# A change to a kernel

A Trainium2 kernel in raw Bass. Each change is traced through the code before it is run; then its result is given, and at the end why.

## The inputs

From the reference program:

~~~python
kernel_name = 'mk_gnn_preln_d4_gnn_r32_41b06c'
~~~

The reference program's inputs, by name, type and shape:

~~~text
x: float32 [3125, 96]
src: int32 [103125]
dst: int32 [103125]
edge_attr_64: float32 [103125, 64]
edge_weight: float32 [103125]
L1_gnn_W_e: float32 [256, 96]
L1_gnn_b_e: float32 [96]
L1_gnn_W_n: float32 [256, 96]
L1_gnn_b_n: float32 [96]
L2_gnn_W1: float32 [96, 96]
L2_gnn_b1: float32 [96]
L2_gnn_W2: float32 [96, 96]
L2_gnn_b2: float32 [96]
L2_gnn_gn1_w: float32 [96]
L2_gnn_gn1_b: float32 [96]
L2_gnn_gn1_a: float32 [96]
L2_gnn_gn2_w: float32 [96]
L2_gnn_gn2_b: float32 [96]
L2_gnn_gn2_a: float32 [96]
L3_gnn_W1: float32 [96, 96]
L3_gnn_b1: float32 [96]
L3_gnn_W2: float32 [96, 96]
L3_gnn_b2: float32 [96]
~~~

## The kernel

This version passes the check below. Parts that the changes do not touch are left out, as marked.

~~~python
from contextlib import ExitStack
import concourse.bass as bass
from concourse import mybir
F32, F16, BF16 = mybir.dt.float32, mybir.dt.float16, mybir.dt.bfloat16
I32, I16 = mybir.dt.int32, mybir.dt.int16
ALU = mybir.AluOpType
ACT = mybir.ActivationFunctionType
AX = mybir.AxisListType
P = 128
N, D, E, DE = 3125, 96, 103125, 64
NT = -(-N // P)
NP = NT * P
LAST = N - (NT - 1) * P
ET = 896
EG = ET // P
WIN = 8
NW = NP // WIN
WPT = P // WIN
WC = WIN * NT
CH = 4
SE = 6
NO_NODE = 4000
QG = 5
TCLAMP = -(-E // P)
ETC = TCLAMP + 16
K_STEPS, ALPHA, BETA = 10, 0.1, 0.9
THETA = BETA ** K_STEPS + ALPHA * sum(BETA ** i for i in range(K_STEPS))
LN_EPS = 1e-5
USCALE = 64.0
RING = 5
EVAC0 = 7
LOSCALE = 2048.0
class Scope:
    def __init__(self, nc, ctx, stage):
        self.nc, self.ctx, self.stage = nc, ctx, stage
    def sb(self, name, shape, dt):
        return self.ctx.enter_context(self.nc.sbuf_tensor(f"{self.stage}_{name}", shape, dt))
    def ps(self, name, shape, dt=F32):
        return self.ctx.enter_context(self.nc.psum_tensor(f"{self.stage}_{name}", shape, dt))
    def sem(self, name):
        return self.ctx.enter_context(self.nc.semaphore(f"{self.stage}_{name}"))
class Chain:
    def __init__(self, eng, sem):
        self.eng, self.sem, self.n = eng, sem, 0
    def __call__(self, ins):
        self.n += 1
        ins.then_inc(self.sem, 1)
        self.eng.wait_ge(self.sem, self.n)
def edge_ranges(nc, src_cols, dst_cols, dst_rows, w_cols, tab_d, row_d, key, smod, wpart):
    with ExitStack() as ctx:
        m = Scope(nc, ctx, "ranges")
        srcI = m.sb("srcI", [P, ETC], I32)
        dstI = m.sb("dstI", [P, ETC], I32)
        rowsI = m.sb("rowsI", [P, EG, P], I32)
        rows16 = m.sb("rows16", [P, EG, P], I16)
        weight = m.sb("weight", [P, ETC], F32)
        least = m.sb("least", [P, EG], F32)
        most = m.sb("most", [P, EG], F32)
        rowno = m.sb("rowno", [P, P], F32)
        colno = m.sb("colno", [P, P], F32)
        ident = m.sb("ident", [P, P], F32)
        ones = m.sb("ones", [P, P], F32)
        spread = m.sb("spread", [P, 2, EG, P], F32)
        up = m.sb("up", [P, ET], F32)
        down = m.sb("down", [P, ET], F32)
        low = m.sb("low", [P, QG], F32)
        high = m.sb("high", [P, QG], F32)
        below = m.sb("below", [P, ET], F32)
        touch = m.sb("touch", [P, ET], F32)
        tileI = rowsI[:, :, :].rearrange("p c e -> p (c e)")[:, 0:ETC]
        left = spread[:, 0, :, :].rearrange("p c e -> p (c e)")[:, 0:ETC]
        r1 = m.sb("r1", [P, QG], F32)
        r2 = m.sb("r2", [P, QG], F32)
        bounds = m.sb("bounds", [P, QG, 2], F32)
        boundsI = m.sb("boundsI", [P, QG, 2], I16)
        bc = m.ps("bc", [P, 4, 512])
        s_in = [m.sem(f"edges_loaded{i}") for i in range(4)]
        s_iota = m.sem("iotas_made")
        s_diag = m.sem("diagonals_made")
        s_bc = m.sem("bounds_broadcast")
        s_r16 = m.sem("small_targets_made")
        s_bounds = m.sem("bounds_made")
        s_tab = m.sem("bounds_stored")
        s_v = m.sem("ranges_dve_chain")
        block = ctx.enter_context(nc.Block())
        @block.sync
        def _(sp):
            sp.dma_start(rowsI[:, :, :], dst_rows.rearrange("(c p) e -> p c e", p=P)).then_inc(s_in[0], 16)
            sp.dma_start(srcI[:, :], src_cols).then_inc(s_in[1], 16)
            sp.dma_start(dstI[:, :], dst_cols).then_inc(s_in[2], 16)
            sp.dma_start(weight[:, :], w_cols).then_inc(s_in[3], 16)
            sp.wait_ge(s_r16, 1)
            sp.dma_start(row_d.rearrange("o (c p e) -> p (o c) e", p=P, e=P), rows16[:, :, :]).then_inc(s_tab, 16)
            sp.wait_ge(s_bounds, 1)
            sp.dma_start(tab_d.rearrange("(q p) b -> p q b", p=P), boundsI[:, :, :]).then_inc(s_tab, 16)
            sp.wait_ge(s_tab, 32)
        @block.gpsimd
        def _(pool):
            nc.gpsimd.iota(colno[:, :], pattern=[[1, P]], base=0, channel_multiplier=0,
                           allow_small_or_imprecise_dtypes=True).then_inc(s_iota, 1)
            nc.gpsimd.iota(rowno[:, :], pattern=[[0, P]], base=0, channel_multiplier=1,
                           allow_small_or_imprecise_dtypes=True).then_inc(s_iota, 1)
            nc.gpsimd.iota(up[:, :], pattern=[[1, ET]], base=1, channel_multiplier=0,
                           allow_small_or_imprecise_dtypes=True).then_inc(s_iota, 1)
            nc.gpsimd.iota(down[:, :], pattern=[[-1, ET]], base=ET, channel_multiplier=0,
                           allow_small_or_imprecise_dtypes=True).then_inc(s_iota, 1)
            nc.gpsimd.iota(low[:, 0:QG - 1], pattern=[[WIN * P, QG - 1]], base=0, channel_multiplier=WIN,
                           allow_small_or_imprecise_dtypes=True).then_inc(s_iota, 1)
            nc.gpsimd.iota(high[:, 0:QG - 1], pattern=[[WIN * P, QG - 1]], base=WIN, channel_multiplier=WIN,
                           allow_small_or_imprecise_dtypes=True).then_inc(s_iota, 1)
            nc.gpsimd.iota(low[:, QG - 1:QG], pattern=[[0, 1]], base=0, channel_multiplier=P,
                           allow_small_or_imprecise_dtypes=True).then_inc(s_iota, 1)
            nc.gpsimd.iota(high[:, QG - 1:QG], pattern=[[0, 1]], base=P, channel_multiplier=P,
                           allow_small_or_imprecise_dtypes=True).then_inc(s_iota, 1)
        @block.tensor
        def _(pe):
            for b in range(2):
                pe.wait_ge(s_diag, b + 1)
                flat = spread[:, b, :, :].rearrange("p c e -> p (c e)")
                for h in range(2):
                    pe.matmul(bc[:, 2 * b + h, 0:ET // 2], ones[:, :], flat[:, h * ET // 2:(h + 1) * ET // 2],
                              start=True, stop=True).then_inc(s_bc, 1)
        @block.vector
        def _(dve):
            do = Chain(dve, s_v)
            dve.wait_ge(s_iota, 8)
            do(nc.vector.tensor_tensor(ident[:, :], rowno[:, :], colno[:, :], ALU.is_equal))
            do(nc.vector.memset(ones[:, :], 1.0))
            dve.wait_ge(s_in[0], 16)
            do(nc.vector.tensor_reduce(least[:, :], rowsI[:, :, :], AX.X, ALU.min))
            nc.vector.tensor_tensor(spread[:, 0, :, :], ident[:, :].unsqueeze(1).to_broadcast([P, EG, P]),
                                    least[:, :].unsqueeze(2).to_broadcast([P, EG, P]), ALU.mult).then_inc(s_diag, 1)
            do(nc.vector.tensor_reduce(most[:, :], rowsI[:, :, :], AX.X, ALU.max))
            nc.vector.tensor_tensor(spread[:, 1, :, :], ident[:, :].unsqueeze(1).to_broadcast([P, EG, P]),
                                    most[:, :].unsqueeze(2).to_broadcast([P, EG, P]), ALU.mult).then_inc(s_diag, 1)
            do(nc.vector.tensor_copy(rows16[:, :, :], rowsI[:, :, :]))
            dve.sem_inc(s_r16, 1)
            dve.wait_ge(s_bc, 4)
            for q in range(QG):
                for h in range(2):
                    cols = slice(h * ET // 2, (h + 1) * ET // 2)
                    do(nc.vector.tensor_scalar(below[:, cols], bc[:, h, 0:ET // 2], high[:, q:q + 1], None,
                                               ALU.is_lt))
                    do(nc.vector.scalar_tensor_tensor(touch[:, cols], bc[:, 2 + h, 0:ET // 2], low[:, q:q + 1],
                                                      below[:, cols], ALU.is_ge, ALU.mult))
                do(nc.vector.tensor_tensor(below[:, :], touch[:, :], down[:, :], ALU.mult))
                do(nc.vector.tensor_reduce(r1[:, q:q + 1], below[:, :], AX.X, ALU.max))
                do(nc.vector.tensor_tensor(touch[:, :], touch[:, :], up[:, :], ALU.mult))
                do(nc.vector.tensor_reduce(r2[:, q:q + 1], touch[:, :], AX.X, ALU.max))
            do(nc.vector.tensor_scalar(bounds[:, :, 0], r1[:, :], -1.0, float(ET), ALU.mult, ALU.add))
            do(nc.vector.tensor_scalar(bounds[:, :, 0], bounds[:, :, 0], float(TCLAMP), None, ALU.min))
            do(nc.vector.scalar_tensor_tensor(bounds[:, :, 1], bounds[:, :, 0], 1.0, r2[:, :], ALU.add, ALU.max))
            nc.vector.tensor_copy(boundsI[:, :, :], bounds[:, :, :]).then_inc(s_bounds, 1)
            dve.wait_ge(s_in[1], 16)
            dve.wait_ge(s_in[2], 16)
            do(nc.vector.tensor_scalar(tileI, srcI[:, :], 7, None, ALU.logical_shift_right))
            do(nc.vector.tensor_scalar(srcI[:, :], srcI[:, :], P - 1, None, ALU.bitwise_and))
            do(nc.vector.scalar_tensor_tensor(key[:, :], dstI[:, :], float(NT), tileI, ALU.mult, ALU.add))
            do(nc.vector.tensor_copy(smod[:, :], srcI[:, :]))
            dve.wait_ge(s_in[3], 16)
            do(nc.vector.tensor_copy(wpart[:, 0, :], weight[:, :]))
            do(nc.vector.tensor_tensor(left, weight[:, :], wpart[:, 0, :], ALU.subtract))
            do(nc.vector.tensor_copy(wpart[:, 1, :], left))
            do(nc.vector.tensor_tensor(left, left, wpart[:, 1, :], ALU.subtract))
            do(nc.vector.tensor_copy(wpart[:, 2, :], left))
# ... lines 166 to 172 stand in the diff
        ident = m.sb("ident16", [P, P], F16)
        kw = m.sb("kw", [P, 3, CH], F16)
        M = m.sb("M", [P, 3, WC, CH], BF16)
        S = m.sb("S", [P, 3, 4, P, CH], BF16)
        Cblk = m.sb("Cblk", [P, NT, P], F16)
        Wblk = m.sb("Wblk", [P, NT, P], F32)
        rowh = Cblk[:, 0, :]
        win = m.ps("win", [P, 4, 512])
        tp = m.ps("tp", [P, 4, 8, P], F16)
        s_const = m.sem("constants_made")
        s_tab = m.sem("table_loaded")
        s_key = m.sem("window_keys")
        s_hot = m.sem("source_onehots")
        s_made = m.sem("operands_made")
        s_built = m.sem("window_built")
        s_evac = m.sem("window_out")
        s_xkey = m.sem("more_keys")
        s_xhot = m.sem("more_source_onehots")
        s_xmade = m.sem("more_operands_made")
        s_xused = m.sem("more_operands_used")
        s_tp = m.sem("tile_transposed")
        s_ct = m.sem("transposed_out")
# ... lines 195 to 206 stand in the diff
            for k in range(NT):
                nc.gpsimd.iota(colsM[:, k * WIN:(k + 1) * WIN, :], pattern=[[NT, WIN], [0, CH]], base=k,
                               channel_multiplier=0, **small).then_inc(s_const, 1)
            nc.gpsimd.iota(colsS[:, :, :], pattern=[[1, P], [0, CH]], base=0, channel_multiplier=0,
                           **small).then_inc(s_const, 1)
            nc.gpsimd.iota(wbase[:, :], pattern=[[WC, NW]], base=0, channel_multiplier=0,
                           **small).then_inc(s_const, 1)
            nc.gpsimd.iota(rowh, pattern=[[0, P]], base=0, channel_multiplier=1,
# ... lines 215 to 221 stand in the diff
                             Cblk[:, :, :].rearrange("p k d -> p (k d)")).then_inc(s_cst, 16)
                sp.dma_start(W_d[bass.ds(j, 1), :, :].rearrange("o p c -> p (o c)"),
                             Wblk[:, :, :].rearrange("p k d -> p (k d)")).then_inc(s_wst, 16)
            sp.wait_ge(s_cst, 16 * NT + 1)
            sp.wait_ge(s_wst, 16 * NT + 1)
        @block.vector
        def _(dve):
            dve.wait_ge(s_const, NT + 3)
            nc.vector.tensor_tensor(ident[:, :], rowh, colsS[:, :, 0], ALU.is_equal).then_inc(s_const, 1)
            dve.wait_ge(s_tab, 16)
            def operands(slot, w, t, keys, hots, made, n):
                nc.vector.tensor_scalar(kw[:, slot, :], key[:, bass.ds(t, CH)], wbase[:, bass.ds(w, 1)], 1000.0,
                                        ALU.subtract, ALU.min).then_inc(keys, 1)
                nc.vector.tensor_tensor(S[:, slot, 0, :, :], colsS[:, :, :],
                                        smod[:, bass.ds(t, CH)].unsqueeze(1).to_broadcast([P, P, CH]),
                                        ALU.is_equal).then_inc(hots, 1)
                dve.wait_ge(keys, n)
                nc.vector.tensor_tensor(M[:, slot, :, :], colsM[:, :, :],
                                        kw[:, slot, :].unsqueeze(1).to_broadcast([P, WC, CH]), ALU.is_equal)
                dve.wait_ge(hots, n)
                nc.vector.tensor_tensor(
                    S[:, slot, 1:4, :, :], S[:, slot, 0, :, :].unsqueeze(1).to_broadcast([P, 3, P, CH]),
# ... lines 244 to 256 stand in the diff
                        with dve.Fori(t + CH, end, CH) as tx:
                            dve.wait_ge(s_xused, dve.snap(more) + 1)
                            dve.reg_add(more, more, 1)
                            operands(2, w0 + b, tx, s_xkey, s_xhot, s_xmade, dve.snap(more))
        @block.tensor
        def _(pe):
            pe.sem_inc(s_built, 2)
            pe.sem_inc(s_xused, 1)
            pe.sem_inc(s_evac, EVAC0)
            pe.sem_inc(s_ct, 4)
            pe.sem_inc(s_cst, 1)
            pe.sem_inc(s_wst, 1)
            pe.wait_ge(s_tab, 16)
            pe.wait_ge(s_const, NT + 4)
            def products(slot, bank, tiles, first):
                for u in tiles:
                    for part in range(4):
                        out = win[:, bank, 0:WC] if part == 0 else win[:, bank, WC:2 * WC]
                        mm = pe.matmul(out, S[:, slot, part, :, u], M[:, slot, :, u],
                                       start=(first and u == 0 and part == 0),
# ... lines 277 to 290 stand in the diff
                        with pe.If(end > t + CH):
                            with pe.Fori(t + CH, end, CH):
                                pe.reg_add(more, more, 1)
                                pe.wait_ge(s_xmade, pe.snap(more))
                                products(2, b, range(CH), False).then_inc(s_xused, 1)
                        products(b % 2, b, range(CH - 1, CH), False).then_inc(s_built, 1)
                pe.wait_ge(s_evac, j * (2 * WPT) + 2 * WPT + EVAC0)
                pe.wait_ge(s_ct, j * 5 + 4)
                for g in range(5):
                    if g == 4:
                        pe.wait_ge(s_ct, j * 5 + 5)
                    for k in range(5):
                        mm = pe.transpose(tp[:, g % 4, k, :], Cblk[:, 5 * g + k, :], ident[:, :])
                    mm.then_inc(s_tp, 1)
        @block.scalar
        def _(act):
            act.preload_act_table(ACT.Copy)
            with act.Fori(0, NT) as j:
                act.wait_ge(s_cst, j * 16 + 1)
                act.wait_ge(s_wst, j * 16 + 1)
                with act.Fori(0, WPT // 4) as q:
                    w0 = j * WPT + q * 4
                    for b in range(4):
                        at = q * (4 * WIN) + b * WIN
                        act.wait_ge(s_built, w0 + b + 3)
                        nc.scalar.activation(Cblk[:, :, bass.ds(at, WIN)],
                                             win[:, b, 0:WC].rearrange("p (k d) -> p k d", d=WIN),
                                             ACT.Copy, scale=0.5).then_inc(s_evac, 1)
                        nc.scalar.activation(Wblk[:, :, bass.ds(at, WIN)],
                                             win[:, b, WC:2 * WC].rearrange("p (k d) -> p k d", d=WIN),
                                             ACT.Copy).then_inc(s_evac, 1)
                for g in range(5):
                    act.wait_ge(s_tp, j * 5 + g + 1)
                    nc.scalar.activation(CT[:, bass.ds(j, 1), g * 5 * P:(g + 1) * 5 * P],
                                         tp[:, g % 4, 0:5, :].rearrange("p k d -> p (k d)").unsqueeze(1), ACT.Copy,
                                         accum_out=indeg[:, bass.ds(j * 5 + g, 1)]).then_inc(s_ct, 1)
def layernorm_relu(nc, do, act_do, x, out, stat, scratch, eps=LN_EPS):
    mean, var, rstd = stat[:, 0, :], stat[:, 1, :], stat[:, 2, :]
    do(nc.vector.tensor_reduce(mean, x, AX.X, ALU.add))
    do(nc.vector.tensor_scalar(mean, mean, 1.0 / D, None, ALU.mult))
    do(nc.vector.tensor_tensor(out, x, mean.unsqueeze(2).to_broadcast([P, NT, D]), ALU.subtract))
    do(nc.vector.tensor_tensor(scratch, out, out, ALU.mult))
    do(nc.vector.tensor_reduce(var, scratch, AX.X, ALU.add))
    do(nc.vector.tensor_scalar(var, var, 1.0 / D, eps, ALU.mult, ALU.add))
    act_do()
    do(nc.vector.reciprocal(rstd, rstd))
    do(nc.vector.tensor_tensor(out, out, rstd.unsqueeze(2).to_broadcast([P, NT, D]), ALU.mult))
    do(nc.vector.tensor_scalar(out, out, 0.0, None, ALU.max))
def propagate(nc, x_in, CT, indeg, x_out_d):
    with ExitStack() as ctx:
        m = Scope(nc, ctx, "layer0")
        x = m.sb("x", [P, NT, D], F32)
        h = m.sb("h", [P, NT, D], F32)
        g = m.sb("g", [P, NT, D], F32)
        U = m.sb("U", [P, 2, NT, 2, D], F16)
        one = m.sb("one", [P, 1], F16)
        stat = m.sb("stat", [P, 3, NT], F32)
        dc = m.sb("dc", [P, NT], F32)
        dr = m.sb("dr", [P, NT], F32)
        gd = m.sb("gd", [P, NT], F32)
        a = m.sb("a", [P, NT], F32)
        c = m.sb("c", [P, NT], F32)
        lo, s, v, d = (h[:, i * RING:(i + 1) * RING, :] for i in range(4))
        acc = m.ps("acc", [P, RING, 512])
        deg = m.ps("deg", [P, 512])
        s_x = m.sem("x_loaded")
        s_one = m.sem("one_made")
        s_deg = m.sem("out_degrees")
        s_v = m.sem("dve_chain")
        s_var = m.sem("root_wanted")
        s_root = m.sem("root_made")
        s_u = m.sem("part_pairs_made")
        s_acc = m.sem("products_done")
        s_lo = m.sem("low_sums_out")
        s_s = m.sem("sums_made")
        s_new = m.sem("values_made")
        s_hi = m.sem("high_parts_made")
        s_d = m.sem("rests_made")
        s_fin = m.sem("x_updated")
        s_st = m.sem("x_stored")
# ... lines 371 to 569 left out
def gated_edges(nc, x_in, src_cols, dst_cols, w_cols, attr, We, be, Wn, bn, tab_d, row_d, P_d, x_out_d, wdeg):
    D2 = 2 * D
    with ExitStack() as ctx:
# ... lines 573 to 577 left out
        dstF = m.sb("dstF", [P, ETC], F32)
        dstI = m.sb("dstI", [P, ETC], I32)
        ew = m.sb("ew", [P, ETC], F32)
        tab = m.sb("tab", [1, NT + 1, 2], I16)
# ... lines 582 to 585 left out
        srcs = m.sb("srcs", [P, 2, SE], I32)
        at = m.sb("at", [DE, 2, SE * P], F32)
        rows = m.sb("rows", [P, 2, SE * P], I16)
# ... lines 589 to 597 left out
        s_tab = m.sem("ranges_loaded")
# ... lines 599 to 623 left out
        def first_range(eng):
            regs = [eng.alloc_register(f"layer1_bound{r}_{eng.engine.name}") for r in range(2)]
            eng.load(regs, tab[0:1, 0:1, :])
            return regs
        def ranges(eng, regs, j):
            why = "edge_ranges clamps the tables"
            t0 = nc.s_assert_within(eng.snap(regs[0]), 0, TCLAMP, skip_runtime_bounds_check_because=why)
            end = nc.s_assert_within(eng.snap(regs[1]), 1, TCLAMP + 1, skip_runtime_bounds_check_because=why)
            eng.load(regs, tab[0:1, bass.ds(j + 1, 1), :])
            return t0, end
        @block.sync
        def _(sp):
            sp.dma_start(tab[:, :, :], tab_d[(QG - 1) * P:(QG - 1) * P + NT + 1, :].rearrange("(o q) b -> o q b", o=1)).then_inc(s_tab, 16)
            sp.dma_start(dstI[:, :], dst_cols).then_inc(s_dst, 16)
            sp.dma_start(ew[:, :], w_cols).then_inc(s_ew, 16)
            sp.dma_start(Wa[:, 0:D], We[2 * D:, :]).then_inc(s_w, 16)
            sp.dma_start(Wa[:, D:], Wn[2 * D:, :]).then_inc(s_w, 16)
            sp.wait_ge(s_tab, 16)
            n = sp.alloc_register("sp_steps")
            sp.reg_mov(n, 0)
            bounds = first_range(sp)
            with sp.Fori(0, NT) as j:
                t0, end = ranges(sp, bounds, j)
                with sp.Fori(t0, end, 2 * SE) as t:
                    p = sp.snap(n)
                    for h in range(2):
# ... lines 650 to 658 left out
                        sp.dma_start(srcs[:, h, :], src_cols[:, bass.ds(first, SE)]).then_inc(s_ix[h], 16)
# ... lines 660 to 664 left out
        def _(pool):
# ... lines 666 to 669 left out
            pool.wait_ge(s_tab, 16)
            loads = pool.alloc_register("pool_loads")
            pool.reg_mov(loads, 0)
            bounds = first_range(pool)
            with pool.Fori(0, NT) as j:
                t0, end = ranges(pool, bounds, j)
                with pool.Fori(t0, end, 2 * SE):
                    pool.reg_add(loads, loads, 16)
                    loaded = pool.snap(loads)
# ... lines 679 to 686 left out
        def _(dve):
# ... lines 688 to 696 left out
            do(nc.vector.tensor_copy(dstF[:, :], dstI[:, :]))
            dve.wait_ge(s_c, 8)
            dve.wait_ge(s_ew, 16)
            dve.wait_ge(s_tab, 16)
# ... lines 701 to 740 left out
            bounds = first_range(dve)
            with dve.Fori(0, NT) as j:
                t0, end = ranges(dve, bounds, j)
                with dve.Fori(t0, end, 2 * SE) as t:
                    p = dve.snap(n)
                    before = nc.s_assert_within(dve.snap(last), 0, NT - 1,
                                                skip_runtime_bounds_check_because="zero or a past j of the loop")
                    dve.reg_add(loads, loads, 16)
                    loaded = dve.snap(loads)
                    dve.reg_add(gathered, gathered, 16 * SE)
                    arrived = dve.snap(gathered)
# ... lines 752 to 761 left out
            end = dve.snap(n)
            logs(1, end - 1)
            accumulate(0, end - 2, NT - 1)
            gated(1, end - 1)
            dve.wait_ge(s_acc, end + 3)
            accumulate(1, end - 1, NT - 1)
            dve.wait_ge(s_acc, end + 4)
# ... lines 769 to 775 left out
        def _(act):
# ... lines 777 to 779 left out
            act.wait_ge(s_tab, 16)
# ... lines 781 to 793 left out
            bounds = first_range(act)
            with act.Fori(0, NT) as j:
                t0, end = ranges(act, bounds, j)
                with act.Fori(t0, end, 2 * SE):
                    p = act.snap(n)
# ... lines 799 to 803 left out
            gates(1, act.snap(n) - 1)
        @block.tensor
        def _(pe):
# ... lines 807 to 814 left out
            pe.wait_ge(s_tab, 16)
# ... lines 816 to 841 left out
            bounds = first_range(pe)
            with pe.Fori(0, NT) as j:
                t0, end = ranges(pe, bounds, j)
                with pe.Fori(t0, end, 2 * SE):
                    p = pe.snap(n)
                    pe.reg_add(loads, loads, 16)
                    loaded = pe.snap(loads)
# ... lines 849 to 852 left out
            for h in range(2):
                aggregate(h, pe.snap(n) + (h - 2))
def residual_gcn(nc, x_in, C_d, layers, x_out_d):
    with ExitStack() as ctx:
        m = Scope(nc, ctx, "layer2")
        C = m.sb("C", [P, NT, NT, P], F16)
# ... lines 859 to 1030 left out
def stream_plan(orders, slots):
    holder, last, uses, loads = [None] * slots, [None] * slots, [], []
    for u, j in enumerate(j for order in orders for j in order):
        hit = j in holder
        if not hit:
            s = holder.index(None) if None in holder else min(range(slots), key=lambda q: last[q])
# ... lines 1037 to 1120 left out
            dve.wait_ge(s_par, 16 * 2 * NL)
            for i in range(NL):
                base = i * NT
                dve.sem_inc(s_h, 1)
                for k in range(NT):
                    dve.wait_ge(s_pr, base + k + 1)
                    nc.vector.tensor_scalar(V[:, k, :], tp[:, k % 2, P:P + D], dinv[:, k:k + 1], None,
                                            ALU.mult).then_inc(s_V, 1)
                for n, j in enumerate(orders[i]):
                    dve.wait_ge(s_acc, base + n + 1)
                    if n == 0:
                        dve.wait_ge(s_V, base + NT)
                    do(nc.vector.tensor_tensor(part[:, n % 2, :], acc[:, n % 4, 0:D], V[:, j, :], ALU.add))
                    nc.vector.scalar_tensor_tensor(h[:, j, :], part[:, n % 2, :], dinv[:, j:j + 1], bias[:, i, :],
                                                   ALU.mult, ALU.add).then_inc(s_o, 1)
                dve.wait_ge(s_o, base + NT)
                if i == 0:
                    do(nc.vector.tensor_scalar(h[:, :, :], h[:, :, :], 0.0, None, ALU.max))
            top, tot = stat[:, 0, :], stat[:, 1, :]
            do(nc.vector.tensor_reduce(top, h[:, :, :], AX.X, ALU.max))
            do(nc.vector.tensor_tensor(h[:, :, :], h[:, :, :], top.unsqueeze(2).to_broadcast([P, NT, D]), ALU.subtract))
            dve.sem_inc(s_exp, 1)
            do(nc.vector.tensor_tensor(x[:, :, :], x[:, :, :], h[:, :, :], ALU.add))
            dve.wait_ge(s_e, 1)
            do(nc.vector.tensor_reduce(tot, V[:, :, :], AX.X, ALU.add))
            dve.sem_inc(s_exp, 1)
            dve.wait_ge(s_e, 2)
            nc.vector.tensor_tensor(x[:, :, :], x[:, :, :], stat[:, 2, :].unsqueeze(2).to_broadcast([P, NT, D]),
                                    ALU.subtract).then_inc(s_fin, 1)
        @block.scalar
        def _(act):
            act.wait_ge(s_var, 1)
            nc.scalar.sqrt(dinv[:, :], dinv[:, :]).then_inc(s_root, 1)
            act.wait_ge(s_var, 2)
            nc.scalar.sqrt(stat[:, 2, :], stat[:, 1, :]).then_inc(s_root, 1)
            for i in range(NL):
                for k in range(NT):
                    act.wait_ge(s_tp, i * NT + k + 1)
                    nc.scalar.activation(hT[:, k % 2, :], tp[0:D, k % 2, 0:P], ACT.Copy).then_inc(s_hT, 1)
            act.wait_ge(s_exp, 1)
            nc.scalar.activation(V[:, :, :], h[:, :, :], ACT.Exp).then_inc(s_e, 1)
            act.wait_ge(s_exp, 2)
            nc.scalar.activation(stat[:, 2, :], stat[:, 1, :], ACT.Ln).then_inc(s_e, 1)
        @block.tensor
        def _(pe):
            pe.wait_ge(s_par, 16 * 2 * NL)
            seen = {}
            for i in range(NL):
                base = i * NT
                pe.wait_ge(s_h, i + 1)
                for k in range(NT):
                    if k >= 2:
                        pe.wait_ge(s_V, base + k - 1)
                    pe.transpose(tp[0:D, k % 2, 0:P], h[:, k, :], ident[:, :]).then_inc(s_tp, 1)
                    pe.wait_ge(s_hT, base + k + 1)
                    pe.matmul(tp[:, k % 2, P:P + D], hT[:, k % 2, :], W[:, i, :], start=True, stop=True).then_inc(s_pr, 1)
                for n in range(NT):
                    j, s, load = uses[base + n]
                    if base + n >= 4:
                        pe.wait_ge(s_o, base + n - 3)
                    if load:
                        seen[s] = seen.get(s, 0) + 16
                        pe.wait_ge(s_W[s], seen[s])
                    for k in range(NT):
                        if n == 0:
                            pe.wait_ge(s_V, base + k + 1)
                        mm = pe.matmul(acc[:, n % 4, 0:D], ring[:, s, k, :], V[:, k, :],
                                       start=(k == 0), stop=(k == NT - 1))
                    mm.then_inc(s_acc, 1)
def gnn(nc, x, src_cols, dst_cols, dst_rows, attr, w_cols, We, be, Wn, bn, W1, b1, W2, b2,
        g1w, g1b, g1a, g2w, g2b, g2a, V1, c1, V2, c2, out):
    tab_d = nc.dram_tensor("range_table", [QG * P, 2], I16, kind="Internal").ap()
    C_d = nc.dram_tensor("C_blocks", [NT, P, NP], F16, kind="Internal").ap()
    W_d = nc.dram_tensor("W_blocks", [NT, P, NP], F32, kind="Internal").ap()
    row_d = nc.dram_tensor("target_rows", [1, ET * P], I16, kind="Internal").ap()
    P_d = nc.dram_tensor("source_terms", [NP, 2 * D], F32, kind="Internal").ap()
    x1_d, x2_d, x3_d = (nc.dram_tensor(f"x_after_{i}", [NP, D], F32, kind="Internal").ap() for i in range(3))
    with ExitStack() as outer:
        o = Scope(nc, outer, "all6")
        indeg = o.sb("indeg", [P, NT * 5], F32)
        CT = o.sb("CT", [P, NT, NP], F16)
        with ExitStack() as ctx:
            m = Scope(nc, ctx, "all7")
            key = m.sb("key", [P, ETC], F32)
            smod = m.sb("smod", [P, ETC], F16)
            wpart = m.sb("wpart", [P, 3, ETC], BF16)
            edge_ranges(nc, src_cols, dst_cols, dst_rows, w_cols, tab_d, row_d, key, smod, wpart)
            build_matrices(nc, tab_d, key, smod, wpart, CT, indeg, C_d, W_d)
        propagate(nc, x, CT, indeg, x1_d)
    with ExitStack() as outer:
        o = Scope(nc, outer, "all8")
        wdeg = o.sb("wdeg", [P, NT], F32)
        gated_edges(nc, x1_d, src_cols, dst_cols, w_cols, attr, We, be, Wn, bn, tab_d, row_d, P_d, x2_d, wdeg)
        residual_gcn(nc, x2_d, C_d, ((W1, b1, g1w, g1b, g1a), (W2, b2, g2w, g2b, g2a)), x3_d)
        weighted_gcn(nc, x3_d, W_d, wdeg, ((V1, c1), (V2, c2)), out)
def kernel(x, src, dst, edge_attr_64, edge_weight, L1_gnn_W_e, L1_gnn_b_e, L1_gnn_W_n, L1_gnn_b_n,
           L2_gnn_W1, L2_gnn_b1, L2_gnn_W2, L2_gnn_b2, L2_gnn_gn1_w, L2_gnn_gn1_b, L2_gnn_gn1_a,
           L2_gnn_gn2_w, L2_gnn_gn2_b, L2_gnn_gn2_a, L3_gnn_W1, L3_gnn_b1, L3_gnn_W2, L3_gnn_b2):
    import numpy as np
    import concourse.bacc as bacc
    from concourse.bass_utils import run_bass_kernel_spmd
    def padded(a, n, value=0):
        a = np.asarray(a)
        out = np.full((n,) + a.shape[1:], value, a.dtype)
        out[:len(a)] = a
        return out
    def columns(a):
        return np.ascontiguousarray(a.reshape(ET, P)[:ETC].T)
    dst_p = padded(dst, ET * P, NO_NODE)
    arrays = {
        "x": padded(x, NP),
        "src_cols": columns(padded(src, ET * P)),
        "dst_cols": columns(dst_p),
        "dst_rows": dst_p.reshape(ET, P),
        "attr": np.ascontiguousarray(padded(edge_attr_64, ET * P).T),
        "w_cols": columns(padded(edge_weight, ET * P)),
        "We": L1_gnn_W_e, "be": L1_gnn_b_e, "Wn": L1_gnn_W_n, "bn": L1_gnn_b_n,
        "W1": L2_gnn_W1, "b1": L2_gnn_b1, "W2": L2_gnn_W2, "b2": L2_gnn_b2,
        "g1w": L2_gnn_gn1_w, "g1b": L2_gnn_gn1_b, "g1a": L2_gnn_gn1_a,
        "g2w": L2_gnn_gn2_w, "g2b": L2_gnn_gn2_b, "g2a": L2_gnn_gn2_a,
        "V1": L3_gnn_W1, "c1": L3_gnn_b1, "V2": L3_gnn_W2, "c2": L3_gnn_b2,
    }
    nc = bacc.Bacc("TRN2", target_bir_lowering=False, num_devices=1)
    args = {}
    for name, a in arrays.items():
        a = arrays[name] = np.ascontiguousarray(a)
        args[name] = nc.dram_tensor(f"in_{name}", a.shape, mybir.dt.from_np(a.dtype), kind="ExternalInput").ap()
    out = nc.dram_tensor("out", (NP, D), F32, kind="ExternalOutput").ap()
    gnn(nc, out=out, **args)
    r = run_bass_kernel_spmd(nc, [{f"in_{name}": a for name, a in arrays.items()}], core_ids=[0])
    return r.results[0]["out"][:N]
~~~

## The check

Each version is built for the chip and then run in the instruction-level simulator with its race detector on. The run must end, and the outputs must be finite and agree with the reference within bounds. A version can fail by a data race, a semaphore race, a deadlock, NaN or inf, wrong values, a read of memory that it has not written, or a refusal by the build. The simulator fills memory that was never written with NaN and refuses most reads of bytes that still belong to an earlier tile.

## Change 1, to the kernel above

~~~diff
--- before.py
+++ after.py
@@ -166,7 +166,7 @@
 def build_matrices(nc, tab_d, key, smod, wpart, CT, indeg, C_d, W_d):
     with ExitStack() as ctx:
         m = Scope(nc, ctx, "build")
-        tab = m.sb("tab", [1, NW, 2], I16)
+        tab = m.sb("tab", [1, NW + 4, 2], I16)
         colsM = m.sb("colsM", [P, WC, CH], F16)
         colsS = m.sb("colsS", [P, P, CH], F16)
         wbase = m.sb("wbase", [P, NW], F32)
@@ -195,12 +195,13 @@
         s_cst = m.sem("C_stored")
         s_wst = m.sem("W_stored")
         block = ctx.enter_context(nc.Block())
-        def window_ranges(eng, regs, w0):
+        def load_ranges(eng, regs, w0):
             eng.load(regs, tab[0:1, bass.ds(w0, 4), :])
+        def window_range(eng, regs, b):
             why = "edge_ranges clamps the tables"
-            return [(nc.s_assert_within(eng.snap(regs[2 * b]), 0, TCLAMP, skip_runtime_bounds_check_because=why),
-                     nc.s_assert_within(eng.snap(regs[2 * b + 1]), 1, TCLAMP + 1,
-                                        skip_runtime_bounds_check_because=why)) for b in range(4)]
+            return (nc.s_assert_within(eng.snap(regs[2 * b]), 0, TCLAMP, skip_runtime_bounds_check_because=why),
+                    nc.s_assert_within(eng.snap(regs[2 * b + 1]), 1, TCLAMP + 1,
+                                       skip_runtime_bounds_check_because=why))
         @block.gpsimd
         def _(pool):
             small = dict(allow_small_or_imprecise_dtypes=True)
@@ -215,7 +216,7 @@
                            **small).then_inc(s_const, 1)
         @block.sync
         def _(sp):
-            sp.dma_start(tab[:, :, :], tab_d[0:NW, :].rearrange("(o q) b -> o q b", o=1)).then_inc(s_tab, 16)
+            sp.dma_start(tab[:, :, :], tab_d[0:NW + 4, :].rearrange("(o q) b -> o q b", o=1)).then_inc(s_tab, 16)
             with sp.Fori(0, NT) as j:
                 sp.wait_ge(s_evac, j * (2 * WPT) + 2 * WPT + EVAC0)
                 sp.dma_start(C_d[bass.ds(j, 1), :, :].rearrange("o p c -> p (o c)"),
@@ -244,13 +245,15 @@
                     wpart[:, :, bass.ds(t, CH)].unsqueeze(2).to_broadcast([P, 3, P, CH]),
                     ALU.mult).then_inc(made, 1)
             regs = [dve.alloc_register(f"dve_bound{r}") for r in range(8)]
+            load_ranges(dve, regs, 0)
             more = dve.alloc_register("dve_more")
             dve.reg_mov(more, 0)
             with dve.Fori(0, NW // 4) as i:
                 w0 = i * 4
-                bounds = window_ranges(dve, regs, w0)
                 for b in range(4):
-                    t, end = bounds[b]
+                    t, end = window_range(dve, regs, b)
+                    if b == 3:
+                        load_ranges(dve, regs, w0 + 4)
                     dve.wait_ge(s_built, w0 + b + 1)
                     operands(b % 2, w0 + b, t, s_key, s_hot, s_made, w0 + b + 1)
                     with dve.If(end > t + CH):
@@ -277,14 +280,16 @@
                                        stop=(u == CH - 1 and part in (0, 3)), skip_group_check=True)
                 return mm
             regs = [pe.alloc_register(f"pe_bound{r}") for r in range(8)]
+            load_ranges(pe, regs, 0)
             more = pe.alloc_register("pe_more")
             pe.reg_mov(more, 0)
             with pe.Fori(0, NT) as j:
                 with pe.Fori(0, WPT // 4) as q:
                     w0 = j * WPT + q * 4
-                    bounds = window_ranges(pe, regs, w0)
                     for b in range(4):
-                        t, end = bounds[b]
+                        t, end = window_range(pe, regs, b)
+                        if b == 3:
+                            load_ranges(pe, regs, w0 + 4)
                         pe.wait_ge(s_evac, 2 * w0 + 2 * b + 1)
                         pe.wait_ge(s_made, w0 + b + 1)
                         products(b % 2, b, range(CH - 1), True)
~~~

### Trace

1. Hunks in order.
 - `tab` grows from `[1, NW, 2]` to `[1, NW + 4, 2]` I16.
 - `window_ranges` is split in two. `load_ranges` loads 8 registers from 4 rows of `tab`. `window_range` snaps registers 2b and 2b+1.
 - The SP DMA into `tab` reads `tab_d[0:NW + 4, :]` and still increments `s_tab` by 16.
 - DVE: a first load of row 0 stands before the loop. Each `b` snaps its own pair, and at `b == 3` rows `w0 + 4` and up are loaded after the snap.
 - PE: the same, inside the nested j, q loops.
 - No PSUM bank and no semaphore count changes.

2. Constants. N=3125 gives NT=25, NP=3200, NW=400, WPT=16, WC=200. E=103125 gives TCLAMP=806 and ETC=822. ET=896, EG=7, QG=5.

3. Are rows 400 to 403 of `tab_d` written? `tab_d` is `[QG * P, 2]`, 640 rows. The store is `tab_d.rearrange("(q p) b -> p q b", p=P)` from all of `boundsI`, so row 400 is q=3, p=16. `low[:, 0:QG - 1]` and `high[:, 0:QG - 1]` cover q=0..3 with base step WIN*P=1024, so q=3, p=16 gives low 3072+128=3200 and high 3208. Every q in `range(QG)` fills `r1` and `r2`. Values are finite: no edge touches a window past 3200 except those near 4000, so r1=0, start=min(896, 806)=806 and end=807. The rows hold real I16 numbers.

4. Is that DRAM data landed before the build stage reads it? `sp.wait_ge(s_tab, 32)` closes the SP program of `edge_ranges`, covering both stores at 16 each, and the block ends after it. The four extra rows travel in the same store as the first 400.

5. The DMA shape: source `(o q) b -> o q b` with o=1 is [1, 404, 2]; `tab` is [1, 404, 2]. They match, at 808 elements each. It is still one DMA with one increment of 16, so both waits for 16 keep their meaning.

6. The first load on each engine. On DVE, `dve.wait_ge(s_tab, 16)` stands before `def operands`, and `load_ranges(dve, regs, 0)` comes after it. On PE, `pe.wait_ge(s_tab, 16)` stands before `def products`, and the load comes later still. The full 16 means the data has landed. The registers are allocated on the line above each load.

7. Bounds of the loads on DVE. Trip i=0: the pre-loop load has rows 0..3, and at b=3 rows 4..7 are loaded. Trip i=1: w0=4, the registers hold 4..7, and 8..11 are loaded. Middle trip i=50: w0=200 uses 200..203 and loads 204..207. Last, i=99: w0=396 uses 396..399 and loads `bass.ds(400, 4)`, rows 400..403, inside 404. With the old size of 400 this would overrun; the enlarged tile closes it.

8. PE. j=0, q=0: w0=0, loads 4. j=0, q=3: w0=12, loads 16. j=1, q=0: w0=16, which matches the load made across the j boundary. j=24, q=3: w0=384+12=396, loads 400..403. The sequence is contiguous over j, so no reload is needed at an outer trip.

9. Can the load at b=3 spoil a value still in use? At b=3, `t, end = window_range(...)` snaps registers 6 and 7 first, and then the load rewrites all eight. `t` and `end` are used afterwards in `operands`, `If(end > t + CH)` and `Fori`. `snap()` is what turns a register into a value that survives a rewrite. `ranges` in `gated_edges` has the same order: snap t0 and end, then `eng.load(regs, ...)`, then the loop over t0, end. For b=0..2, nothing writes `regs` between the load and their snaps. The values are the same as before the change.

10. Could a prefetch be skipped by a branch? `load_ranges` stands outside `dve.If` and `pe.If`, under a Python `if b == 3`, so it is emitted once per unrolled body and runs each trip. DVE and PE have separate registers, with no sharing.

11. Does the last prefetch, never consumed, harm anything? It reads written bytes of a live `tab` before the engine reaches the end of the block. No snap follows it, so no assertion is tested on its contents, and 806/807 would satisfy the limits anyway.

12. Semaphores. The protocol around operands is untouched: DVE waits `s_built >= w0+b+1` and PE waits `s_evac >= 2*w0+2*b+1` and `s_made >= w0+b+1`. The loads touch no semaphore. PE products for slot b%2 still pair with the same `t` and `end` comparisons on both engines, so the counts of extra chunks in `more` agree.

13. SBUF space, since CT is large. Per partition: CT 25*3200*2=160000; indeg 500; key 3288; smod 1644; wpart 4932. Sum 170364. Build stage: tab 1616, colsM 1600, colsS 1024, wbase 1600, ident16 256, kw 24, M 4800, S 12288, Cblk 6400, Wblk 12800. Sum 42408. Total 212772 against 224 KiB minus 16 KiB = 212992: 220 bytes left. Every tensor line of this stage is printed.

14. Does rounding break that? With each tensor rounded to 32 bytes: indeg 512, key 3296, smod 1664, wpart 4960, CT 160000, sum 170432; tab 1632 and kw 32 make the stage 42432. Total 212864, leaving 128. With 64-byte rounding: 512+160000+3328+1664+4992=170496, and the stage with tab 1664 and kw 64 is 42496, total 212992, exactly the limit. So `tab` fits in all three countings, though narrowly. The Trainium skill, on SBUF size, gives about 208 KiB usable; it does not say whether small constants take more. This stays a residual risk of refusal, not a shown fault.

15. Register pressure: before, eight snapped bounds were live at once; now each b snaps only its own pair, but the loaded registers stay live until their snaps, and after the load at `b == 3` all eight are live beside that pair. The pressure does not fall: about ten bound values are live at the peak, where there were eight.

16. Weighing. No ordering or value fault appears. The riskiest new access is the last prefetch of rows 400..403, closed by `tab = m.sb("tab", [1, NW + 4, 2], I16)` with the DMA of `tab_d[0:NW + 4, :]`. The one open margin is SBUF space, with 16 more bytes against roughly 220 left. The forecast is a pass, with a build refusal as the alternative.

Verdict before the run: it passes the check (chance of passing: 86 in 100).

### Result

The version was refused by the build.

~~~text
AssertionError: ran out of SBUF while allocating tensor build_Wblk (dt.float32[128, 25, 128]); need 12800B, have 12768B (base=216576, top=229344)
  line 1254, in kernel: gnn(nc, out=out, **args)
  line 1213, in gnn: build_matrices(nc, tab_d, key, smod, wpart, CT, indeg, C_d, W_d)
  line 178, in build_matrices: Wblk = m.sb("Wblk", [P, NT, P], F32)
  line 37, in sb: return self.ctx.enter_context(self.nc.sbuf_tensor(f"{self.stage}_{name}", shape, dt))
~~~

## Trying a fix

The message says that `build_Wblk` needs 12800 bytes per partition (25*128*4) and has 12768, from base=216576 to top=229344: 32 short. Rounding every tensor to 64 bytes, the tensors before `Wblk` take 170496 + 29696 = 200192, and 16384 of reserve gives exactly that base. The line `tab = m.sb("tab", [1, NW + 4, 2], I16)` set it off: 1616 bytes need padding, where 1600 needed none. The last prefetch needs the four rows. A repair that keeps them must free 32 bytes elsewhere. `kw` holds 24 bytes but costs a whole padded slot, while `wpart` holds 4932 in 4960 or 4992. Both fit in 4956. Packing them touches neither the prefetch nor the table. BF16 serves `kw`: keys 0 to 199 stay exact.

~~~diff
--- before.py
+++ after.py
@@ -164,5 +164,5 @@
             do(nc.vector.tensor_tensor(left, left, wpart[:, 1, :], ALU.subtract))
             do(nc.vector.tensor_copy(wpart[:, 2, :], left))
-def build_matrices(nc, tab_d, key, smod, wpart, CT, indeg, C_d, W_d):
+def build_matrices(nc, tab_d, key, smod, wpart, kw, CT, indeg, C_d, W_d):
     with ExitStack() as ctx:
         m = Scope(nc, ctx, "build")
@@ -172,5 +172,4 @@
         wbase = m.sb("wbase", [P, NW], F32)
         ident = m.sb("ident16", [P, P], F16)
-        kw = m.sb("kw", [P, 3, CH], F16)
         M = m.sb("M", [P, 3, WC, CH], BF16)
         S = m.sb("S", [P, 3, 4, P, CH], BF16)
@@ -1209,7 +1208,9 @@
             key = m.sb("key", [P, ETC], F32)
             smod = m.sb("smod", [P, ETC], F16)
-            wpart = m.sb("wpart", [P, 3, ETC], BF16)
+            parts = m.sb("wpart", [P, 3 * ETC + 3 * CH], BF16)
+            wpart = parts[:, 0:3 * ETC].rearrange("p (s t) -> p s t", t=ETC)
+            kw = parts[:, 3 * ETC:3 * ETC + 3 * CH].rearrange("p (s t) -> p s t", t=CH)
             edge_ranges(nc, src_cols, dst_cols, dst_rows, w_cols, tab_d, row_d, key, smod, wpart)
-            build_matrices(nc, tab_d, key, smod, wpart, CT, indeg, C_d, W_d)
+            build_matrices(nc, tab_d, key, smod, wpart, kw, CT, indeg, C_d, W_d)
         propagate(nc, x, CT, indeg, x1_d)
     with ExitStack() as outer:
~~~

Dropping `kw` as a tensor lowers the base by 64 under 64-byte rounding, leaving 12832 for `Wblk`; under 32-byte rounding it lowers it by 32, leaving exactly 12800. `parts` stays at 4992 or 4960. The two views are disjoint contiguous runs. BF16 cannot turn a key outside 0 to 199 into a match, because integers up to 256 are exact. New risks are the indexing of rearranged views and a fault in the prefetch that the refusal hid; both look small. Chance of passing: 87 in 100.

The patched version passed the check.

The run confirms that the freed padding lets `Wblk` fit and that the prefetch and `kw` in BF16 pass the check's data; it was not run on a chip. It does not settle whether the build rounds to 64 or 32 bytes, since the patch suffices under both. The patch cures the fault and keeps the whole change. It gives up F16 for `kw`, whose bytes are now also held during `edge_ranges`.

## Why change 1 failed

The rule that decides this case is a space budget: the padded sizes of all SBUF tensors alive together must fit below the top that the allocator uses, on every partition, even where a tensor such as `tab` has one partition. The budget comes from the build's allocator. Before the change, `tab` ended on a multiple of both 32 and 64, so it carried no padding. The first try's 64-byte rounding meets the printed base exactly; 32-byte rounding needs 128 more bytes of unexplained use, and both are short by the same amount.

On a chip. The build refuses this version, so no program exists and nothing reaches a chip.

The trace in hindsight. Steps 13 and 14 went wrong. Step 13 took "224 KiB minus 16 KiB = 212992" as the allocator's exact limit, although the Trainium skill gives only about 208 KiB usable. With 16 KiB reserved, the printed top leaves 212960. Step 14's 64-byte total of 212992, called "exactly the limit", is therefore 32 bytes over that figure. Its 32-byte total was measured against the same wrong limit. The step still concluded that `tab` fits "in all three countings", and the forecast was a pass. The printed shapes already showed a nearly full memory in which the old `tab` had needed no padding.

Step 3 also misread row 400, and step 11 repeats its values. E = 805*128 + 85, so edge row 805 mixes real targets with `NO_NODE`. Its least is below 3208 and its most is 4000, so it touches the window. The bounds are 805 and 806, not 806 and 807. They are finite and inside the asserted limits, so the conclusions of both steps stand.

To carry over. When a change enlarges or adds any SBUF tensor in a stage whose total lies within a few hundred bytes of the nominal 208 KiB, add up the padded sizes under both 32-byte and 64-byte rounding, and treat the nominal figure as approximate. Here 16 more bytes of data cost 32 or 64 bytes of space, and a total that by the 64-byte count exactly met the nominal limit was refused.
